# A change to a kernel

A Trainium2 kernel in raw Bass. Each change is traced through the code before it is run; then its result is given, and at the end why.

## The inputs

From the reference program:

~~~python
kernel_name = 'mk_vit_tower_cls_d2_tok_img256_r4_68784e'
~~~

The reference program's inputs, by name, type and shape:

~~~text
x: float32 [128, 1, 96, 96]
cls_tok: float32 [1, 1, 64]
L0_tok_W: float32 [7, 64]
L0_tok_b: float32 [64]
L0_attn_base_phases: float32 [2048, 64]
L0_attn_Wk1: float32 [64, 64]
L0_attn_bk1: float32 [64]
L0_attn_Wk2: float32 [64, 32]
L0_attn_bk2: float32 [32]
L0_attn_Wq1: float32 [64, 64]
L0_attn_bq1: float32 [64]
L0_attn_Wq2: float32 [64, 32]
L0_attn_bq2: float32 [32]
L0_attn_Wvc: float32 [64, 64]
L0_attn_bvc: float32 [64]
L0_attn_Wvp: float32 [64, 64]
L0_attn_bvp: float32 [64]
L0_attn_Wg1: float32 [64, 16]
L0_attn_bg1: float32 [16]
L0_attn_Wg2: float32 [16, 2]
L0_attn_bg2: float32 [2]
L0_attn_ln_g: float32 [64]
L0_attn_ln_b: float32 [64]
L0_attn_Wo: float32 [64, 64]
L0_attn_bo: float32 [64]
L0_ffn_Wg: float32 [8, 64]
L0_ffn_bg: float32 [8]
L0_ffn_W1: float32 [8, 256, 64]
L0_ffn_b1: float32 [8, 256]
L0_ffn_W2: float32 [8, 64, 256]
L0_ffn_b2: float32 [8, 64]
L1_attn_nu_log: float32 [64]
L1_attn_theta_log: float32 [64]
L1_attn_gamma_log: float32 [64]
L1_attn_B_re: float32 [64, 64]
L1_attn_B_im: float32 [64, 64]
L1_attn_C_re: float32 [64, 64]
L1_attn_C_im: float32 [64, 64]
L1_ffn_ln1_w: float32 [64]
L1_ffn_ln2_w: float32 [64]
L1_ffn_wq: float32 [64, 64]
L1_ffn_wk: float32 [32, 64]
L1_ffn_wv: float32 [32, 64]
L1_ffn_wo: float32 [64, 64]
L1_ffn_router_w: float32 [8, 64]
L1_ffn_w1: float32 [8, 170, 64]
L1_ffn_w2: float32 [8, 64, 170]
L1_ffn_w3: float32 [8, 170, 64]
~~~

## The kernel

This version passes the check below. Parts that the changes do not touch are left out, as marked.

~~~python
import numpy as np
import concourse.bass as bass
from concourse import mybir
from contextlib import ExitStack
F32 = mybir.dt.float32
F32R = mybir.dt.float32r
ALU = mybir.AluOpType
ACT = mybir.ActivationFunctionType
AX = mybir.AxisListType
B = 128
D = 64
L = 65
# ... lines 13 to 17 left out
BG = 8
NBG = B // BG
IMG = 96
GRID = 8
# ... lines 22 to 87 left out
NH, HD = 4, 16
# ... lines 89 to 95 left out
def columns(widths):
    out, at = {}, 0
    for name, w in widths.items():
        out[name] = slice(at, at + w)
        at += w
    return out, at
# ... lines 102 to 108 left out
    ec, _ = columns(EARLY)
# ... lines 110 to 187 left out
    c, _ = columns(EARLY)
# ... lines 189 to 199 left out
def project0(nc, early, c, h, n_all, minus_half, nT, phi, gate_diff):
    with ExitStack() as ctx:
# ... lines 202 to 216 left out
        with nc.Block() as block:
# ... lines 218 to 289 left out
            def _(pe):
# ... lines 291 to 298 left out
                def first_layer(g):
                    pe.wait_ge(p_nT, g + 1)
                    need(pe, p_tanh1, g)
                    for at, n in pieces():
                        last = pe.matmul(psA[:, at:at + n], early[0:D + 1, c["wkq1"]],
                                         nT[:, bass.ds(g * TOK + at, n)], start=True, stop=True)
                    last.then_inc(p_A, 1)
                def gates_first_layer(g):
# ... lines 307 to 309 left out
                    for at, n in pieces():
                        last = pe.matmul(psG[:, at:at + n], early[0:D + 1, c["wg1"]],
                                         nT[:, bass.ds(g * TOK + at, n)], start=True, stop=True)
                    last.then_inc(p_G, 1)
                def second_layer(g):
                    pe.wait_ge(p_tanh1, g + 1)
                    need(pe, p_tanh2, g)
                    for at, n in pieces():
                        last = pe.matmul(psB[:, at:at + n], early[:, c["wkq2"]], tanh1[:, at:at + n],
# ... lines 319 to 434 left out
def combine0(nc, early, c, h, n_all, minus_half, nT, content, gates, cs, cs_diag):
    with ExitStack() as ctx:
# ... lines 437 to 451 left out
        with nc.Block() as block:
# ... lines 453 to 526 left out
            def _(pe):
                ident = early[:, c["ident"]]
                def position_values(g):
                    need(pe, m_z, g)
                    for at, n in pieces():
                        last = pe.matmul(psP[:, at:at + n], early[0:D + 1, c["wvp"]],
                                         nT[:, bass.ds(g * TOK + at, n)], start=True, stop=True)
# ... lines 534 to 538 left out
                    take_waits(pe, m_taken)
                    for t in range(T):
                        last = pe.transpose(psC[:, t, :], ct[:, t * B:(t + 1) * B], ident[0:64, 0:64])
                    last.then_inc(m_C, 1)
                    pe.wait_ge(m_z, g + 1)
                    for t in range(T):
                        last = pe.matmul(psQ[:, t, :], z[:, t, :], cs_diag[:, bass.ds(g * T + t, 1), :].squeeze(1),
                                         start=True, stop=True)
                    last.then_inc(m_Q, 1)
                def projection(g):
                    pe.wait_ge(m_normed, g + 1)
                    need(pe, m_NT, g)
                    take_waits(pe, m_taken)
                    for t in range(T):
                        last = pe.transpose(psN[:, t * B:(t + 1) * B], normed[:, t, :], ident)
                    last.then_inc(m_N, 1)
                    pe.wait_ge(m_NT, g + 1)
                    need(pe, m_sum, g)
                    for t in range(T):
                        last = pe.matmul(psW[:, t, :], normedT[:, t * B:(t + 1) * B], early[0:D + 1, c["wo0"]],
                                         start=True, stop=True)
                    last.then_inc(m_W, 1)
                pe.wait_ge(m_ones, 1)
                position_values(0)
                streams(0)
                with pe.Fori(0, NT - 1) as g:
                    position_values(g + 1)
                    projection(g)
                    streams(g + 1)
                projection(NT - 1)
HIDDEN_RING = 8
def top_two(dve, chain, val, room, descend, big):
    eq, ranked, left, best, first, second, m1, m2 = room
    for at, (values, place, top) in enumerate(((val, first, m1), (left, second, m2))):
        over = lambda x: x.unsqueeze(2).to_broadcast([B, T, E])
        yield from chain.spread(dve.tensor_reduce(top, values, axis=AX.X, op=ALU.max))
        yield from chain.spread(dve.tensor_tensor(eq, values, over(top), ALU.is_equal))
        yield from chain.spread(dve.tensor_tensor(ranked, eq, descend, ALU.mult))
        yield from chain.spread(dve.tensor_reduce(best, ranked, axis=AX.X, op=ALU.max))
        yield from chain.spread(dve.tensor_tensor(place, ranked, over(best), ALU.is_equal))
        if at == 0:
            yield from chain.spread(dve.scalar_tensor_tensor(left, place, -big, values, ALU.mult, ALU.add))
TOP_TWO_LINKS = 11
def moe(nc, layer, late, early, src, resid, out, minus_half):
    c, ec = columns(LATE)[0], columns(EARLY)[0]
    up_cols, down_cols, gate_cols = (c[f"{k}{layer}"] for k in ("up", "down", "gate"))
    NUP = up_cols.stop - up_cols.start
    PAIRS = E // 2
    CPP = 4 if layer == 0 else 3
    UPG = PAIRS * 2 * CPP
    with ExitStack() as ctx:
        room = Room(nc, ctx, f"moe{layer}")
        sb, ps = room.sb, room.ps
        w_hi, w_lo = sb("w_hi", [128, NUP + E], F32R), sb("w_lo", [128, NUP + E], F32R)
        nTr = sb("nT_parts", [128, L * B], F32R)
        nT_tile = sb("nT_tile", [128, TOK], F32R)
        nrm, split = sb("nrm", [B, T, D]), sb("split", [B, T, 128])
        cen, sq, stats = sb("cen", [B, T, D]), sb("sq", [B, T, D]), sb("stats", [B, 3, T])
        hid = [sb(f"hid{k}", [128, HALF]) for k in range(HIDDEN_RING)]
        sil = [sb(f"silu{k}", [128, HALF]) for k in range(4)] if layer else None
        y = sb("y", [128, PAIRS, TOK])
        scaled = sb("scaled", [B, T, E * D])
        sum4, sum2, sum1 = sb("sum4", [B, T, 4 * D]), sb("sum2", [B, T, 2 * D]), sb("sum1", [B, T, D])
        weights = sb("weights", [B, L, E])
        small = {k: sb("r_" + k, [B, T, E]) for k in "val eq ranked left first second d prob a".split()}
        tiny = {k: sb("r_" + k, [B, T]) for k in "m0 m1 m2 best diff ex den rec w2 sum".split()}
        if layer == 1:
            base = sb("base", [B, T, E])
            base_set, = room.sems("base_set")
        psU = [ps(f"psU{k}", 128, HALF) for k in range(4)]
        psY = [ps(f"psY{k}", 128, HALF) for k in range(2)]
        psM = ps("psM", 128, TOK)
        (step, w_hi_set, w_lo_set, rstd_asked, rstd, n_set, hi_set, lo_set, T_mm, nTr_set, tile_set, L_mm,
         L_read, exp_asked, exp_set, routed, up_mm, hid_act, hid_dve, down_mm, y_out, out_mm, scaled_set,
         summed, added, stored, pool_step) = room.sems(
            "step w_hi_set w_lo_set rstd_asked rstd n_set hi_set lo_set T_mm nTr_set tile_set L_mm "
            "L_read exp_asked exp_set routed up_mm hid_act hid_dve down_mm y_out out_mm scaled_set "
            "summed added stored pool_step")
        ident = early[:, ec["ident"]]
        def at(share):
# ... lines 619 to 625 stand in the diff
            pair, half, k = u // (2 * CPP), u // CPP % 2, u % CPP
            if layer == 0:
                return pair, half, 4 * pair + 2 * (k % 2) + k // 2
            return pair, half, 3 * pair + k
        def downs(u):
            pair, half, k = u // (2 * CPP), u // CPP % 2, u % CPP
            w = late[:, down_cols].rearrange("p (n d) -> p n d", d=D)
            if layer == 0:
                if k % 2 == 0:
                    return None
                j = k // 2
                return half, [(s, u - 1 + s, w[:, 4 * pair + 2 * s + j, :], j == 0, j == 1) for s in range(2)]
            if k == 0:
                return None
            if k == 1:
                return half, [(s, u - 1 + s, w[:, 4 * pair + s, :], True, False) for s in range(2)]
            return half, [(s, u, w[:, 4 * pair + 2 + s, :], False, True) for s in range(2)]
        def wait_hidden(eng, g, u):
            if layer == 1:
                need(eng, hid_dve, g * UPG + (u + 1))
            elif u % 2 == 0:
                need(eng, hid_act, g * (UPG // 2) + (u // 2 + 1))
            else:
                need(eng, hid_dve, g * (UPG // 2) + (u // 2 + 1))
        DOWNS_PER = 2
        def wait_ring(eng, g, u):
            v = u - HIDDEN_RING
            in_step = v % CPP // 2 + 1 if layer == 0 else (1, 1, 2)[v % CPP]
            need(eng, down_mm, g * (2 * PAIRS * DOWNS_PER) + (v // CPP * DOWNS_PER + in_step))
        act_taken, = room.sems("act_taken")
        with nc.Block() as block:
            @block.gpsimd
            def _(pool):
                chain = Chain(pool, pool_step)
                def deviation(g):
                    rstd_step(pool, stats, minus_half, rstd_asked, rstd, g + 1)
                def add_up(g):
                    pool.wait_ge(scaled_set, (g + 1) * T)
                    need(pool, added, g)
                    chain.link(pool.tensor_tensor(sum4[:, :, :], scaled[:, :, 0:4 * D], scaled[:, :, 4 * D:8 * D], ALU.add))
                    pool.sem_inc(summed, 1)
                    chain.link(pool.tensor_tensor(sum2[:, :, :], sum4[:, :, 0:2 * D], sum4[:, :, 2 * D:4 * D], ALU.add))
                    chain.link(pool.tensor_tensor(sum1[:, :, :], sum2[:, :, 0:D], sum2[:, :, D:2 * D], ALU.add))
                    tile = resid[:, bass.ds(g * T, T), :]
                    pool.tensor_tensor(tile, tile, sum1[:, :, :], ALU.add).then_inc(added, 1)
                    pool.wait_ge(added, g + 1)
                def exponentials(g):
                    if layer == 1:
                        pool.wait_ge(exp_asked, g + 1)
                        pool.tensor_tensor(small["prob"][:, :, :], base[:, :, :], small["d"][:, :, :], ALU.pow).then_inc(exp_set, 1)
                if layer == 1:
                    pool.memset(base[:, :, :], float(np.e)).then_inc(base_set, 1)
                    pool.wait_ge(base_set, 1)
                for g in range(2):
                    deviation(g)
                    exponentials(g)
                with pool.Fori(1, NT - 1) as g:
                    chain.enter(g - 1, 3)
                    deviation(g + 1)
                    add_up(g - 1)
                    exponentials(g + 1)
                chain.leave(NT - 2)
                for g in (NT - 2, NT - 1):
                    chain.enter(0, 3)
                    add_up(g)
                    chain.leave(1)
            @block.sync
            def _(sp):
                if layer == 1:
                    with sp.Fori(0, NT) as g:
                        sp.wait_ge(added, g + 1)
                        sp.dma_start(out[:, bass.ds(g * T, T), :], resid[:, bass.ds(g * T, T), :]).then_inc(stored, 16)
                    sp.wait_ge(stored, 16 * NT)
            @block.scalar
            def _(act):
                act.copy(w_hi[:, 0:NUP], late[:, up_cols]).then_inc(w_hi_set, 1)
                act.copy(w_hi[:, NUP:], late[:, gate_cols]).then_inc(w_hi_set, 1)
                def high_parts(g):
                    act.wait_ge(n_set, g + 1)
                    need(act, T_mm, g)
# ... lines 706 to 714 left out
                def body(g, front):
                    for u in range(UPG):
# ... lines 717 to 720 left out
                            act.activation(sil[u % 4][:, :], psU[2 * (u % 2)][:, 0:HALF], ACT.Silu).then_inc(hid_act, 1)
                        elif u % 2 == 0:
                            wait_ring(act, g, u)
                            act.activation(hid[u % HIDDEN_RING][:, :], psU[u % 4][:, 0:HALF], ACT.Relu,
                                           bias=late[:, c["b1"]][:, chunk_of(u)[2]:chunk_of(u)[2] + 1]).then_inc(hid_act, 1)
                        v = u - DOWN_LAG - 1
                        if v >= 0 and v % CPP == CPP - 1:
                            read_y(g, v // CPP)
                        if front and u == HI_AT:
                            high_parts(g + 1)
                        if front and u == NT_AT:
                            keep_transposed(g + 1)
                        if front and u == EXP_AT:
                            exponentials(g + 1)
                    for k in range((UPG - DOWN_LAG - 1) // CPP, 2 * PAIRS):
                        read_y(g, k)
                def read_y(g, k):
                    pair, half = k // 2, k % 2
                    act.wait_ge(down_mm, (g * (2 * PAIRS) + (k + 1)) * DOWNS_PER)
                    need(act, out_mm, g * T)
                    dst = y[:, pair, half * HALF:(half + 1) * HALF]
                    if layer == 0:
                        ins = act.activation(dst, psY[half][:, 0:HALF], ACT.Identity, bias=late[:, c["b2"]][:, pair:pair + 1])
                    else:
                        ins = act.copy(dst, psY[half][:, 0:HALF])
                    ins.then_inc(y_out, 1)
                high_parts(0)
                keep_transposed(0)
                exponentials(0)
                body(0, True)
                with act.Fori(1, NT - 1) as g:
                    body(g, True)
                body(NT - 1, False)
            @block.vector
            def _(dve):
                chain = Chain(dve, step)
                dve.wait_ge(w_hi_set, 2)
                dve.tensor_tensor(w_lo[:, 0:NUP], late[:, up_cols], w_hi[:, 0:NUP].bitcast(F32), ALU.subtract).then_inc(w_lo_set, 1)
                dve.tensor_tensor(w_lo[:, NUP:], late[:, gate_cols], w_hi[:, NUP:].bitcast(F32), ALU.subtract).then_inc(w_lo_set, 1)
                def norm(g):
                    tile = src[:, bass.ds(g * T, T), :]
                    mean, var = stats[:, 0, :], stats[:, 1, :]
                    if layer == 0:
                        yield from chain.spread(dve.tensor_reduce(mean, tile, axis=AX.X, op=ALU.add))
                        yield from chain.spread(dve.tensor_scalar(mean, mean, 1.0 / D, None, ALU.mult))
                        yield from chain.spread(dve.tensor_tensor(cen[:, :, :], tile, over_width(mean), ALU.subtract))
                        tile = cen[:, :, :]
                    yield from chain.spread(dve.tensor_tensor(sq[:, :, :], tile, tile, ALU.mult))
                    yield from chain.spread(dve.tensor_reduce(var, sq[:, :, :], axis=AX.X, op=ALU.add))
                    dve.tensor_scalar(var, var, 1.0 / D, EPS_LN if layer == 0 else EPS_RMS, ALU.mult, ALU.add).then_inc(rstd_asked, 1)
                    yield
                    dve.wait_ge(rstd, g + 1)
                    rs = over_width(stats[:, 2, :])
                    if layer == 1:
                        yield from chain.spread(dve.tensor_tensor(cen[:, :, :], tile, rs, ALU.mult))
                        tile, rs = cen[:, :, :], late[:, c["ln2"]].unsqueeze(1).to_broadcast([B, T, D])
                    need(dve, lo_set, g)
                    dve.tensor_tensor(nrm[:, :, :], tile, rs, ALU.mult).then_inc(n_set, 1)
                    yield
                    dve.wait_ge(n_set, g + 1)
                    dve.wait_ge(hi_set, g + 1)
                    dve.tensor_tensor(split[:, :, D:], nrm[:, :, :], split[:, :, 0:D], ALU.subtract).then_inc(lo_set, 1)
                    yield
                NORM_STEPS = 5 if layer == 0 else 3
                descend = early[:, ec["descend"]].rearrange("b (t e) -> b t e", e=E)
                def route(g):
                    S = {k: v[:, :, :] for k, v in small.items()}
                    V = {k: v[:, :] for k, v in tiny.items()}
                    over = lambda x: x.unsqueeze(2).to_broadcast([B, T, E])
                    logits = psM[:, TOK:TOK + T * E].rearrange("b (t e) -> b t e", e=E)
                    dst = weights[:, bass.ds(g * T, T), :]
                    dve.wait_ge(L_mm, g + 1)
                    if layer == 0:
                        dve.tensor_tensor(S["val"], logits, late[:, c["gbias0"]].unsqueeze(1).to_broadcast([B, T, E]),
                                          ALU.add).then_inc(L_read, 1)
                        yield
                        dve.wait_ge(L_read, g + 1)
                    else:
                        yield from chain.spread(dve.tensor_reduce(V["m0"], logits, axis=AX.X, op=ALU.max))
                        dve.tensor_tensor(S["d"], logits, over(V["m0"]), ALU.subtract).then_inc(L_read, 1)
                        yield
                        dve.wait_ge(L_read, g + 1)
                        dve.sem_inc(exp_asked, 1)
                        for _ in range(14):
                            yield
                        dve.wait_ge(exp_set, g + 1)
                        yield from chain.spread(dve.tensor_reduce(V["sum"], S["prob"], axis=AX.X, op=ALU.add))
                        yield from chain.spread(dve.reciprocal(V["rec"], V["sum"]))
                        yield from chain.spread(dve.tensor_tensor(S["val"], S["prob"], over(V["rec"]), ALU.mult))
                    yield from top_two(dve, chain, S["val"], (S["eq"], S["ranked"], S["left"], V["best"], S["first"],
                                       S["second"], V["m1"], V["m2"]), descend, 3e38 if layer == 0 else 3.0)
                    if layer == 0:
                        dve.tensor_tensor(V["diff"], V["m2"], V["m1"], ALU.subtract).then_inc(exp_asked, 1)
                        yield
                        yield
                        dve.wait_ge(exp_set, g + 1)
                        yield from chain.spread(dve.tensor_scalar(V["den"], V["ex"], 1.0, None, ALU.add))
                        yield from chain.spread(dve.reciprocal(V["rec"], V["den"]))
                        yield from chain.spread(dve.tensor_tensor(V["w2"], V["ex"], V["rec"], ALU.mult))
                        one, two = V["rec"], V["w2"]
                    else:
                        yield from chain.spread(dve.tensor_tensor(V["den"], V["m1"], V["m2"], ALU.add))
                        yield from chain.spread(dve.tensor_scalar(V["den"], V["den"], 1e-9, None, ALU.add))
                        yield from chain.spread(dve.reciprocal(V["rec"], V["den"]))
                        one, two = V["m1"], V["m2"]
                    yield from chain.spread(dve.tensor_tensor(S["first"], S["first"], over(one), ALU.mult))
                    yield from chain.spread(dve.tensor_tensor(S["second"], S["second"], over(two), ALU.mult))
                    if layer == 0:
                        dve.tensor_tensor(dst, S["first"], S["second"], ALU.add).then_inc(routed, 1)
                    else:
                        yield from chain.spread(dve.tensor_tensor(S["a"], S["first"], S["second"], ALU.add))
                        dve.tensor_tensor(dst, S["a"], over(V["rec"]), ALU.mult).then_inc(routed, 1)
                    yield
                    dve.wait_ge(routed, g + 1)
                ROUTE_STEPS = TOP_TWO_LINKS + (5 if layer == 0 else 10)
                def stationary(g):
                    dve.wait_ge(nTr_set, g + 1)
                    need(dve, L_mm, g)
                    dve.tensor_copy(nT_tile[:, :], tiles(nTr, g).bitcast(F32)).then_inc(tile_set, 1)
                def weigh(g, t):
                    dve.wait_ge(out_mm, g * T + (t + 1))
                    if t == 0:
                        need(dve, summed, g)
                    dve.tensor_tensor(scaled[:, t, :].rearrange("b (e d) -> b e d", e=E),
                                      psM[:, 512 * (t % 2):512 * (t % 2) + E * D].rearrange("b (e d) -> b e d", e=E),
                                      weights[:, bass.ds(g * T + t, 1), :].squeeze(1).unsqueeze(2).to_broadcast([B, E, D]),
                                      ALU.mult).then_inc(scaled_set, 1)
                def body(g, before, front):
                    n, r = norm(g + 1), route(g + 1)
                    for u in range(UPG):
                        if before and u in SCALE_AT:
                            weigh(g - 1, SCALE_AT.index(u))
                        if layer == 1:
                            dve.wait_ge(hid_act, g * UPG + (u + 1))
                            wait_ring(dve, g, u)
                            dve.tensor_tensor(hid[u % HIDDEN_RING][:, :], psU[2 * (u % 2) + 1][:, 0:HALF], sil[u % 4][:, :],
                                              ALU.mult).then_inc(hid_dve, 1)
                        elif u % 2 == 1:
                            dve.wait_ge(up_mm, g * UPG + (u + 1))
                            wait_ring(dve, g, u)
                            k = chunk_of(u)[2]
                            dve.tensor_scalar(hid[u % HIDDEN_RING][:, :], psU[u % 4][:, 0:HALF], late[:, c["b1"]][:, k:k + 1],
                                              0.0, ALU.add, ALU.max).then_inc(hid_dve, 1)
                        if front and u == NT_AT + 2:
                            stationary(g + 1)
                        if front and u < ROUTE_AT:
                            next(n, None)
                        elif front:
                            next(r, None), next(r, None)
                    if front:
                        for _ in n:
                            pass
                        for _ in r:
                            pass
                chain.enter(0, NORM_STEPS + ROUTE_STEPS)
                for _ in norm(0):
                    pass
                stationary(0)
                for _ in route(0):
                    pass
                chain.leave(1)
                chain.enter(0, NORM_STEPS + ROUTE_STEPS)
                body(0, False, True)
                chain.leave(1)
                with dve.Fori(1, NT - 1) as g:
                    chain.enter(g - 1, NORM_STEPS + ROUTE_STEPS)
                    body(g, True, True)
# ... lines 888 to 892 left out
            def _(pe):
# ... lines 894 to 944 left out
                def body(g, before, front):
                    for u in range(UPG):
# ... lines 947 to 953 left out
                        if front and u == T_AT:
                            transposes(g + 1)
                        if front and u == L_AT:
# ... lines 957 to 1084 left out
def project1(nc, late, early, h, x, minus_half, nT, qx, kx):
    c, ec = columns(LATE)[0], columns(EARLY)[0]
    with ExitStack() as ctx:
# ... lines 1088 to 1095 left out
        with nc.Block() as block:
# ... lines 1097 to 1158 left out
            def _(pe):
# ... lines 1160 to 1166 left out
                def product(g, psum, w, read, done):
# ... lines 1168 to 1170 left out
                    for at, n in pieces():
                        last = pe.matmul(psum[:, at:at + n], late[0:D, c[w]], nT[:, bass.ds(g * TOK + at, n)],
                                         start=True, stop=True)
                    last.then_inc(done, 1)
                def fold(g):
                    pe.wait_ge(k_parts_set, g + 1)
                    need(pe, k_set, g)
                    for at, n in pieces():
                        last = pe.matmul(psF[:, at:at + n], late[:, c["fold"]], k_parts[:, at:at + n], start=True, stop=True)
# ... lines 1180 to 1190 left out
def heads1(nc, late, early, nT, qx, kx):
# ... lines 1192 to 1196 left out
    with ExitStack() as ctx:
# ... lines 1198 to 1218 left out
        with nc.Block() as block:
# ... lines 1220 to 1238 left out
            def _(pe):
# ... lines 1240 to 1268 left out
                def values(i, k):
# ... lines 1270 to 1274 left out
                    for n in range(2 * NH):
                        b, hd = 2 * k + n // NH, n % NH
                        at = (b % (BG // 2) * NH + hd) * (HD + 1)
                        last = pe.matmul(psO[:, at:at + HD + 1], probT[k % 2][:, n, :], val[:, b, hd // 2, :],
# ... lines 1279 to 1428 left out
    c, _ = columns(LATE)
# ... lines 1430 to 1479 left out
def resize_matrix(n):
    scale = n / GRID
    at = (np.arange(GRID) + 0.5) * scale - 0.5
    w = np.maximum(0.0, 1.0 - np.abs(at[:, None] - np.arange(n)[None, :]) / scale)
# ... lines 1484 to 1521 left out
def packed(widths, parts):
    cols, total = columns(widths)
    out = np.zeros((128, total), np.float32)
    for name, at in cols.items():
        a = np.asarray(parts[name], np.float32)
        out[:a.shape[0], at] = a.reshape(a.shape[0], -1)
# ... lines 1528 to 1601 left out
~~~

## The check

Each version is built for the chip and then run in the instruction-level simulator with its race detector on. The run must end, and the outputs must be finite and agree with the reference within bounds. A version can fail by a data race, a semaphore race, a deadlock, NaN or inf, wrong values, a read of memory that it has not written, or a refusal by the build. The simulator fills memory that was never written with NaN and refuses most reads of bytes that still belong to an earlier tile.

## Change 1, to the kernel above

~~~diff
--- before.py
+++ after.py
@@ -619,7 +619,7 @@
             return int(share * UPG)
         OUT_AT = [at(0.03) + 1 + k for k in range(T)]
         SCALE_AT = [u + 1 for u in OUT_AT]
-        HI_AT, T_AT, NT_AT, L_AT, ROUTE_AT = (at(s) for s in (0.25,0.32,0.37,0.42,0.44))
+        HI_AT, T_AT, NT_AT, L_AT, ROUTE_AT = (at(s) for s in (0.12,0.26,0.30,0.36,0.40))
         EXP_AT = ROUTE_AT + (2 if layer else 6)
         DOWN_LAG = 3
         def chunk_of(u):
~~~

### Trace

1. The diff has one hunk, and it changes one tuple of shares. `HI_AT, T_AT, NT_AT, L_AT, ROUTE_AT` become `at(s)` of (0.12, 0.26, 0.30, 0.36, 0.40), and `EXP_AT` follows `ROUTE_AT`. These set the unit `u` at which ACT, PE and DVE work on group g+1. Affected are, among others, the n_set, hi_set, lo_set, T_mm, nTr_set, tile_set, L_mm and exp waits, and the turns of psM. No shape or allocation changes.

2. Numbers. `scaled[:, :, 4 * D:8 * D]` gives E = 8, so PAIRS = 4. `UPG = PAIRS * 2 * CPP` is 32 for layer 0 and 24 for layer 1.
   - Layer 0: HI 8→3, T 10→8, NT 11→9, L 13→11, ROUTE 14→12, EXP 20→18.
   - Layer 1: HI 6→2, T 7→6, NT 8→7, L 10→8, ROUTE 10→9, EXP 12→11.

3. How many units does DVE need before n_set? `norm` advances by one `next(n, None)` per unit. `chain.spread` itself is left out, but printed lines fix its yield count. In layer 0 `route` does the val add with one yield, then 11 spread links, then the `diff` line that increments exp_asked. At two nexts per unit and one yield per link, that line is call 13, at ROUTE_AT + 6, which is exactly `EXP_AT`. One yield per spread is therefore used.

4. Layer 0, HI_AT = 3. The calls are: reduce, scale, cen, sq, var, the rstd_asked line, then `nrm` with `.then_inc(n_set, 1)` as call 7, at u = 6. ACT parks after u = 3 in `act.wait_ge(n_set, g + 1)`, having issued the hidden chunks for u = 0 and 2. Can DVE reach u = 6 meanwhile? Its own chunks are odd: u = 1, 3, 5 wait only `up_mm` and the ring. The ring entries for u < 8 refer to the previous group's downs. With four psU tiles, up(4) needs chunk 0 (ACT, done) and up(5) needs chunk 1 (DVE, done). The weigh calls at u = 2..6 wait out_mm, which OUT_AT = 1..5 supplies. By the printed lines DVE gets to u = 6, n_set rises and ACT resumes. PE's body is partly left out, but nothing shown blocks here.

5. Layer 1, HI_AT = 2. The norm calls are: sq (u = 0), var reduce (u = 1), rstd_asked (u = 2), the wait on rstd with cen (u = 3), then `nrm ... .then_inc(n_set, 1)` (u = 4). The same question is asked: can DVE reach u = 4 while ACT stands after u = 2?

6. In layer 1 every DVE unit begins with `dve.wait_ge(hid_act, g * UPG + (u + 1))`, before `next(n, None)`. ACT produces that count by one Silu per unit, `ACT.Silu).then_inc(hid_act, 1)`. Take g = 0:
   - ACT issues Silu for u = 0, 1, 2, so hid_act reaches 3.
   - At the end of u = 2, `if front and u == HI_AT: high_parts(g + 1)` runs, whose first line waits n_set ≥ 2. `norm(0)` before the body gave only 1.
   - DVE passes u = 0, 1, 2 and makes norm calls 1 to 3. At u = 3 it waits hid_act ≥ 4.
   - The fourth Silu sits behind high_parts in ACT's program. The second n_set sits in norm call 5, behind DVE's u = 3 and u = 4 waits.

   ACT waits for DVE and DVE waits for ACT. Both instruction streams are in order, and the Trainium skill says the ScalarE and VectorE queues are strict FIFO, so neither increment can overtake its wait.

7. Can another engine raise either count? n_set is incremented only in DVE's `norm` among the printed lines, and hid_act in layer 1 only by ACT. Pool finishing rstd does not help, because DVE has not reached call 4. Before the change HI_AT was 6: Silu for u = 0..6 gave hid_act 7, so DVE passed u = 4 and raised n_set. It then waited at u = 5 only for hi_set, which ACT could give.

8. The remaining places. T_AT = 6 in layer 1 coincides with the last weigh, at SCALE_AT = 6, a reuse of psM. The deciding lines of `transposes` are left out, and that point is never reached in layer 1. ROUTE_AT = 9 still leaves nine norm calls in layer 1 against seven needed, and 12 against nine in layer 0.

9. Weighing. Layer 0 appears to run with ACT merely delayed. Layer 1 meets a circular wait in its first body, on every schedule: ACT on n_set = 2, DVE on hid_act = 4. The forecast is a deadlock, with no race or wrong value found ahead of it in the printed lines.

Verdict before the run: it deadlocks (chance of passing: 3 in 100).

### Result

The version deadlocked.

~~~text
DeadlockException: Deadlock detected!
simulate(): machine quiescent with 33 timeline(s) still parked — deadlock:
  core 0 I-4090: parked on SemWait { wait: SyncWait { sync_type: semaphore, id: 128, ant_name: Some("moe1_exp_asked"), wait_mode: sem_ge_imm, wait_value: Some(2), wait_reg: None }, receive_overhead_ns: 35 }
  core 0 I-4195: parked on SemWait { wait: SyncWait { sync_type: semaphore, id: 120, ant_name: Some("moe1_n_set"), wait_mode: sem_ge_imm, wait_value: Some(2), wait_reg: None }, receive_overhead_ns: 4 }
  core 0 I-4665: parked on SemWait { wait: SyncWait { sync_type: semaphore, id: 132, ant_name: Some("moe1_hid_act"), wait_mode: sem_ge_imm, wait_value: Some(4), wait_reg: None }, receive_overhead_ns: 7 }
  core 0 I-5280: parked on SemWait { wait: SyncWait { sync_type: semaphore, id: 133, ant_name: Some("moe1_hid_dve"), wait_mode: sem_ge_imm, wait_value: Some(4), wait_reg: None }, receive_overhead_ns: 29 }
[cut]
~~~

## Trying a fix

Step 6 found it: ACT's moe1_n_set ≥ 2 waits behind DVE's moe1_hid_act ≥ 4. The cut message's moe1_exp_asked and moe1_hid_dve waits follow. HI_AT must reach norm call 5, u = 4. `stationary` at NT_AT + 2 = 9 also overtakes layer 1's L_AT = 8, likely another cycle.

~~~diff
--- before.py
+++ after.py
@@ -622,4 +622,6 @@
         HI_AT, T_AT, NT_AT, L_AT, ROUTE_AT = (at(s) for s in (0.12,0.26,0.30,0.36,0.40))
         EXP_AT = ROUTE_AT + (2 if layer else 6)
+        if layer == 1:
+            HI_AT, L_AT = 4, NT_AT + 2
         DOWN_LAG = 3
         def chunk_of(u):
~~~

With HI_AT = 4, hid_act reaches 5 before ACT parks, so DVE passes u = 4 and raises n_set. L_AT = 9 lets PE supply unit 9 before it likely waits for tile_set, as the old equality of L_AT and NT_AT + 2 did. Layer 0 keeps its new places. The risk is the left-out PE order, above all psM's turn at T_AT = 6, where the last weigh also falls. A pass is likely. Chance of passing: 88 in 100.

The patched version passed the check.

The run confirms that layer 1's deadlock is gone and that layer 0 runs with the new places; the patched version was not run on a chip. The patch cures the fault. It gives up a part of the change in layer 1: `HI_AT` is 4 instead of 2 and `L_AT` 9 instead of 8, still ahead of the old 6 and 10. The cycle named at `L_AT` = 8 is a guess at left-out lines, and no run tested that half alone.

## Why change 1 failed

The deciding rule comes from the code: ScalarE may enter `high_parts(g + 1)` only after it has issued the Silu that VectorE needs to reach the `norm` call with `.then_inc(n_set, 1)`. In layer 1 that is the fifth call, at u = 4, so `HI_AT` must be at least 4. The old share 0.25 gave 6, two units to spare.

The Trainium skill's page on PSUM calls both queues strict FIFO, so a chip would hang too (not run).

The trace in hindsight. The forecast was right, and steps 5 and 6 decided it. Step 8 is false in "nine norm calls in layer 1 against seven needed, and 12 against nine in layer 0": `norm` has six yields in layer 1 and eight in layer 0, with no work after the last, so six and eight calls are needed. Step 6's "every DVE unit begins with" the `hid_act` wait holds for g = 0, the case that matters; for g ≥ 1 `weigh` comes first at the units in `SCALE_AT`. The weigh units in steps 4 and 8 rest on T = 5, whose line is left out; step 4's view that TensorE does not block rests on a body that is partly left out, as it says. The patched version keeps layer 0's shares as the change set them and passed, which bears out step 4. It also keeps `T_AT` = 6 in layer 1, so its pass answers the psM doubt of step 8.

To carry over. When a wait is moved earlier in one engine's unrolled loop, count which of that engine's later increments the awaited producer needs before it can signal, separately for each layer's unit count and generator steps.
